# Depth of the weight staging ring in the attention phase

A Trainium2 kernel in raw Bass, reviewed for correctness before it was run.

## The reference

~~~python
import numpy as np
import jax
import jax.numpy as jnp
def _softmax(x, axis=-1):
    return jax.nn.softmax(x, axis=axis)
def _gelu(x):
    return jax.nn.gelu(x, approximate=True)
def _silu(x):
    return jax.nn.silu(x)
def _sigmoid(x):
    return jax.nn.sigmoid(x)
def _layernorm(x, axis=-1, eps=1e-05):
    m = jnp.mean(x, axis=axis, keepdims=True)
    v = jnp.var(x, axis=axis, keepdims=True)
    return (x - m) / jnp.sqrt(v + eps)
def _scatter_add(tgt, idx, src, axis=0):
    return tgt.at[idx].add(src)
def _segment_sum(src, seg, n):
    return jax.ops.segment_sum(src, seg, n)
kernel_name = 'mk_cond_resid_d4_seqx_r8_055f47'
def setup_inputs(seed: int=0):
    np.random.seed(seed)
    _w = jnp.asarray
    def _rec_inputs():
        import jax
        import jax.numpy as jnp
        _rk = jax.random.key(seed)
        x = 7.22e-05 + 1 * jax.random.normal(jax.random.fold_in(_rk, 1), (8, 128, 512), jnp.float32)
        _lenS = 128 - jax.random.randint(jax.random.fold_in(_rk, 7), (8,), 0, max(1, 128 // 4) + 1, jnp.int32)
        _lenS2 = 128 - jax.random.randint(jax.random.fold_in(_rk, 8), (8,), 0, max(1, 128 // 4) + 1, jnp.int32)
        itok_B_2_6 = jax.random.randint(jax.random.fold_in(_rk, 11), (8,), 2, 7, jnp.int32)
        itok_B_1_7 = jax.random.randint(jax.random.fold_in(_rk, 12), (8,), 1, 8, jnp.int32)
        itok_B_0_23 = jax.random.randint(jax.random.fold_in(_rk, 13), (8,), 0, 24, jnp.int32)
        itok_Bx16_0_63 = jax.random.randint(jax.random.fold_in(_rk, 14), (8, 16), 0, 64, jnp.int32)
        itok_B_207_1644 = jax.random.randint(jax.random.fold_in(_rk, 15), (8,), 207, 1645, jnp.int32)
        return (x, itok_B_2_6, itok_B_1_7, itok_B_0_23, itok_Bx16_0_63, itok_B_207_1644)
    x, itok_B_2_6, itok_B_1_7, itok_B_0_23, itok_Bx16_0_63, itok_B_207_1644 = _rec_inputs()
    def _L0_cond_setup():
        import jax, jax.numpy as jnp
        import numpy as np
        B, N, H, F = (4, 64, 512, 1376)
        L, R, RANK = (1, 16, 16)
        SCALE = 0.5
        key = jax.random.key(seed)
        ks = jax.random.split(key, 12)
        nrm = lambda k, shape, fan: jax.random.normal(k, shape, jnp.float32) * fan ** (-0.5)
        inp = {'x': jax.random.normal(ks[0], (B, N, H), jnp.float32), 'W_gate': nrm(ks[1], (F, H), H), 'W_up': nrm(ks[2], (F, H), H), 'W_down': nrm(ks[3], (H, F), F), 'A_gate': nrm(ks[4], (L, R, RANK, H), H), 'B_gate': nrm(ks[5], (L, R, F, RANK), RANK), 'A_up': nrm(ks[6], (L, R, RANK, H), H), 'B_up': nrm(ks[7], (L, R, F, RANK), RANK), 'A_down': nrm(ks[8], (L, R, RANK, F), F), 'B_down': nrm(ks[9], (L, R, H, RANK), RANK), 'lora_indices': jax.random.randint(ks[10], (B,), 0, R), 'layer_idx': 0}
        return inp
    _L0_cond_all = _L0_cond_setup()
    _L0_cond_in = {k: v for k, v in _L0_cond_all.items() if k in ('W_gate', 'W_up', 'W_down', 'A_gate', 'B_gate', 'A_up', 'B_up', 'A_down', 'B_down')}
    del _L0_cond_all
    def _L1_cond_setup():
        import jax, jax.numpy as jnp
        import numpy as np
        B, S, D_IN, D_OUT = (4, 256, 512, 512)
        N_ADAPTERS, MAX_RANK = (8, 16)
        key = jax.random.key(seed)
        ks = jax.random.split(key, 7)
        x = jax.random.normal(ks[0], (B, S, D_IN), dtype=jnp.float32)
        weight = jax.random.normal(ks[1], (D_OUT, D_IN), dtype=jnp.float32) * (1.0 / np.sqrt(D_IN))
        bias = jax.random.normal(ks[2], (D_OUT,), dtype=jnp.float32) * 0.01
        lora_a_weights = jax.random.normal(ks[3], (N_ADAPTERS, MAX_RANK, D_IN), dtype=jnp.float32) * (1.0 / np.sqrt(D_IN))
        lora_b_weights = jax.random.normal(ks[4], (N_ADAPTERS, D_OUT, MAX_RANK), dtype=jnp.float32) * 0.02
        scaling_factors = jax.random.uniform(ks[5], (N_ADAPTERS,), dtype=jnp.float32, minval=0.5, maxval=2.0)
        adapter_id = jax.random.randint(ks[6], (B,), 0, N_ADAPTERS, dtype=jnp.int64)
        return {'x': x, 'weight': weight, 'bias': bias, 'lora_a_weights': lora_a_weights, 'lora_b_weights': lora_b_weights, 'scaling_factors': scaling_factors, 'adapter_id': adapter_id}
    _L1_cond_all = _L1_cond_setup()
    _L1_cond_in = {k: v for k, v in _L1_cond_all.items() if k in ('weight', 'bias', 'lora_a_weights', 'lora_b_weights', 'scaling_factors')}
    del _L1_cond_all
    def _L2_cond_setup():
        import jax, jax.numpy as jnp
        import numpy as np
        R = 16
        ALPHA = 32
        SCALING = ALPHA / R
        SLOTS = 32
        IN_F = 512
        OUT_F = 512
        B, T = (8, 128)
        key = jax.random.key(seed)
        k1, k2, k3, k4, k5, k6 = jax.random.split(key, 6)
        x = jax.random.normal(k1, (B, T, IN_F), dtype=jnp.float32)
        adapter_mapping = jax.random.randint(k2, (B,), 0, SLOTS, dtype=jnp.int32)
        W = jax.random.normal(k3, (OUT_F, IN_F), dtype=jnp.float32) * 0.02
        b = jax.random.normal(k4, (OUT_F,), dtype=jnp.float32) * 0.02
        lora_As = jax.random.normal(k5, (SLOTS, IN_F, R), dtype=jnp.float32) * 0.02
        lora_Bs = jax.random.normal(k6, (SLOTS, R, OUT_F), dtype=jnp.float32) * 0.02
        return {'x': x, 'adapter_mapping': adapter_mapping, 'W': W, 'b': b, 'lora_As': lora_As, 'lora_Bs': lora_Bs}
    _L2_cond_all = _L2_cond_setup()
    _L2_cond_in = {k: v for k, v in _L2_cond_all.items() if k in ('W', 'b', 'lora_As', 'lora_Bs')}
    del _L2_cond_all
    def _L3_cond_setup():
        import jax, jax.numpy as jnp
        import numpy as np
        B, S, HID = (4, 128, 512)
        D, HQ, HK = (128, 32, 8)
        PAGES, PSIZE, NPP = (64, 32, 16)
        THETA = 10000.0
        EPS = 1e-06
        SCALE = 1.0 / float(np.sqrt(D))
        def _rmsnorm(t, w):
            var = jnp.mean(t * t, axis=-1, keepdims=True)
            return t * jax.lax.rsqrt(var + EPS) * w
        def _rope(t, pos):
            inv_freq = 1.0 / THETA ** (jnp.arange(0, D, 2, dtype=jnp.float32) / D)
            freqs = pos[..., None].astype(jnp.float32) * inv_freq
            cos = jnp.cos(freqs)[:, :, None, :]
            sin = jnp.sin(freqs)[:, :, None, :]
            t1, t2 = (t[..., :D // 2], t[..., D // 2:])
            return jnp.concatenate([t1 * cos - t2 * sin, t2 * cos + t1 * sin], axis=-1)
        key = jax.random.key(seed)
        ks = jax.random.split(key, 10)
        x = jax.random.normal(ks[0], (B, S, HID), jnp.float32)
        Wq = jax.random.normal(ks[1], (HQ * D, HID), jnp.float32) * 0.02
        Wk = jax.random.normal(ks[2], (HK * D, HID), jnp.float32) * 0.02
        Wv = jax.random.normal(ks[3], (HK * D, HID), jnp.float32) * 0.02
        Wo = jax.random.normal(ks[4], (HID, HQ * D), jnp.float32) * 0.02
        q_norm_w = jax.random.uniform(ks[5], (D,), jnp.float32)
        k_norm_w = jax.random.uniform(ks[6], (D,), jnp.float32)
        k_cache = jax.random.normal(ks[7], (PAGES, PSIZE, HK, D), jnp.float32)
        v_cache = jax.random.normal(ks[8], (PAGES, PSIZE, HK, D), jnp.float32)
        block_table = jnp.arange(B * NPP, dtype=jnp.int32).reshape(B, NPP)
        cache_seqlens = jax.random.randint(ks[9], (B,), 0, 475).astype(jnp.int32)
        return dict(x=x, Wq=Wq, Wk=Wk, Wv=Wv, Wo=Wo, q_norm_w=q_norm_w, k_norm_w=k_norm_w, k_cache=k_cache, v_cache=v_cache, block_table=block_table, cache_seqlens=cache_seqlens)
    _L3_cond_all = _L3_cond_setup()
    _L3_cond_in = {k: v for k, v in _L3_cond_all.items() if k in ('Wq', 'Wk', 'Wv', 'Wo', 'q_norm_w', 'k_norm_w', 'k_cache', 'v_cache')}
    del _L3_cond_all
    return {'x': x, 'itok_B_2_6': itok_B_2_6, 'itok_B_1_7': itok_B_1_7, 'itok_B_0_23': itok_B_0_23, 'itok_Bx16_0_63': itok_Bx16_0_63, 'itok_B_207_1644': itok_B_207_1644, 'L0_cond_W_gate': _L0_cond_in['W_gate'], 'L0_cond_W_up': _L0_cond_in['W_up'], 'L0_cond_W_down': _L0_cond_in['W_down'], 'L0_cond_A_gate': _L0_cond_in['A_gate'], 'L0_cond_B_gate': _L0_cond_in['B_gate'], 'L0_cond_A_up': _L0_cond_in['A_up'], 'L0_cond_B_up': _L0_cond_in['B_up'], 'L0_cond_A_down': _L0_cond_in['A_down'], 'L0_cond_B_down': _L0_cond_in['B_down'], 'L1_cond_weight': _L1_cond_in['weight'], 'L1_cond_bias': _L1_cond_in['bias'], 'L1_cond_lora_a_weights': _L1_cond_in['lora_a_weights'], 'L1_cond_lora_b_weights': _L1_cond_in['lora_b_weights'], 'L1_cond_scaling_factors': _L1_cond_in['scaling_factors'], 'L2_cond_W': _L2_cond_in['W'], 'L2_cond_b': _L2_cond_in['b'], 'L2_cond_lora_As': _L2_cond_in['lora_As'], 'L2_cond_lora_Bs': _L2_cond_in['lora_Bs'], 'L3_cond_Wq': _L3_cond_in['Wq'], 'L3_cond_Wk': _L3_cond_in['Wk'], 'L3_cond_Wv': _L3_cond_in['Wv'], 'L3_cond_Wo': _L3_cond_in['Wo'], 'L3_cond_q_norm_w': _L3_cond_in['q_norm_w'], 'L3_cond_k_norm_w': _L3_cond_in['k_norm_w'], 'L3_cond_k_cache': _L3_cond_in['k_cache'], 'L3_cond_v_cache': _L3_cond_in['v_cache']}
def reference(x, itok_B_2_6, itok_B_1_7, itok_B_0_23, itok_Bx16_0_63, itok_B_207_1644, L0_cond_W_gate, L0_cond_W_up, L0_cond_W_down, L0_cond_A_gate, L0_cond_B_gate, L0_cond_A_up, L0_cond_B_up, L0_cond_A_down, L0_cond_B_down, L1_cond_weight, L1_cond_bias, L1_cond_lora_a_weights, L1_cond_lora_b_weights, L1_cond_scaling_factors, L2_cond_W, L2_cond_b, L2_cond_lora_As, L2_cond_lora_Bs, L3_cond_Wq, L3_cond_Wk, L3_cond_Wv, L3_cond_Wo, L3_cond_q_norm_w, L3_cond_k_norm_w, L3_cond_k_cache, L3_cond_v_cache):
    import jax
    import jax.numpy as jnp
    def _L0_cond_ref(x, W_gate, W_up, W_down, A_gate, B_gate, A_up, B_up, A_down, B_down, lora_indices, layer_idx):
        import jax, jax.numpy as jnp
        import numpy as np
        B, N, H, F = (4, 64, 512, 1376)
        L, R, RANK = (1, 16, 16)
        SCALE = 0.5
        def lora_add(base, inp, A, B):
            Ab = A[layer_idx][lora_indices]
            Bb = B[layer_idx][lora_indices]
            t = jnp.einsum('bri,bni->bnr', Ab, inp)
            return base + jnp.einsum('bor,bnr->bno', Bb, t) * SCALE
        gate = lora_add(jnp.einsum('bnh,fh->bnf', x, W_gate), x, A_gate, B_gate)
        up = lora_add(jnp.einsum('bnh,fh->bnf', x, W_up), x, A_up, B_up)
        act = jax.nn.silu(gate) * up
        down = lora_add(jnp.einsum('bnf,hf->bnh', act, W_down), act, A_down, B_down)
        return down
    def _L1_cond_ref(x, weight, bias, lora_a_weights, lora_b_weights, scaling_factors, adapter_id):
        import jax, jax.numpy as jnp
        import numpy as np
        B, S, D_IN, D_OUT = (4, 256, 512, 512)
        N_ADAPTERS, MAX_RANK = (8, 16)
        base = jnp.einsum('bsi,oi->bso', x, weight) + bias
        a_sel = lora_a_weights[adapter_id]
        b_sel = lora_b_weights[adapter_id]
        scale = scaling_factors[adapter_id]
        low = jnp.einsum('bsi,bri->bsr', x, a_sel)
        delta = jnp.einsum('bsr,bor->bso', low, b_sel)
        return base + scale[:, None, None] * delta
    def _L2_cond_ref(x, adapter_mapping, W, b, lora_As, lora_Bs):
        import jax, jax.numpy as jnp
        import numpy as np
        R = 16
        ALPHA = 32
        SCALING = ALPHA / R
        SLOTS = 32
        IN_F = 512
        OUT_F = 512
        B, T = (8, 128)
        base_out = jnp.einsum('bti,oi->bto', x, W) + b
        A = lora_As[adapter_mapping]
        Bm = lora_Bs[adapter_mapping]
        lora_h = jnp.einsum('bti,bir->btr', x, A)
        lora_out = jnp.einsum('btr,bro->bto', lora_h, Bm)
        return base_out + lora_out * SCALING
    def _L3_cond_ref(x, Wq, Wk, Wv, Wo, q_norm_w, k_norm_w, k_cache, v_cache, block_table, cache_seqlens):
        import jax, jax.numpy as jnp
        import numpy as np
        B, S, HID = (4, 128, 512)
        D, HQ, HK = (128, 32, 8)
        PAGES, PSIZE, NPP = (64, 32, 16)
        THETA = 10000.0
        EPS = 1e-06
        SCALE = 1.0 / float(np.sqrt(D))
        def _rmsnorm(t, w):
            var = jnp.mean(t * t, axis=-1, keepdims=True)
            return t * jax.lax.rsqrt(var + EPS) * w
        def _rope(t, pos):
            inv_freq = 1.0 / THETA ** (jnp.arange(0, D, 2, dtype=jnp.float32) / D)
            freqs = pos[..., None].astype(jnp.float32) * inv_freq
            cos = jnp.cos(freqs)[:, :, None, :]
            sin = jnp.sin(freqs)[:, :, None, :]
            t1, t2 = (t[..., :D // 2], t[..., D // 2:])
            return jnp.concatenate([t1 * cos - t2 * sin, t2 * cos + t1 * sin], axis=-1)
        bsz, seqlen, _ = x.shape
        q = jnp.einsum('bsd,ed->bse', x, Wq).reshape(bsz, seqlen, HQ, D)
        k = jnp.einsum('bsd,ed->bse', x, Wk).reshape(bsz, seqlen, HK, D)
        v = jnp.einsum('bsd,ed->bse', x, Wv).reshape(bsz, seqlen, HK, D)
        q = _rmsnorm(q, q_norm_w)
        k = _rmsnorm(k, k_norm_w)
        pos = cache_seqlens[:, None] + jnp.arange(seqlen)[None, :]
        q = _rope(q, pos)
        k = _rope(k, pos)
        L = NPP * PSIZE
        kc = k_cache[block_table].reshape(bsz, L, HK, D)
        vc = v_cache[block_table].reshape(bsz, L, HK, D)
        k_all = jnp.concatenate([kc, k], axis=1)
        v_all = jnp.concatenate([vc, v], axis=1)
        valid_c = jnp.arange(L)[None, :] < cache_seqlens[:, None]
        valid = jnp.concatenate([valid_c, jnp.ones((bsz, seqlen), dtype=bool)], axis=1)
        rep = HQ // HK
        k_all = jnp.repeat(k_all, rep, axis=2)
        v_all = jnp.repeat(v_all, rep, axis=2)
        scores = jnp.einsum('bqhd,bkhd->bhqk', q, k_all) * SCALE
        scores = jnp.where(valid[:, None, None, :], scores, -1e+30)
        probs = jax.nn.softmax(scores, axis=-1)
        o = jnp.einsum('bhqk,bkhd->bqhd', probs, v_all)
        o = o.reshape(bsz, seqlen, HQ * D)
        return jnp.einsum('bse,de->bsd', o, Wo)
    x = x + _L0_cond_ref(x, L0_cond_W_gate, L0_cond_W_up, L0_cond_W_down, L0_cond_A_gate, L0_cond_B_gate, L0_cond_A_up, L0_cond_B_up, L0_cond_A_down, L0_cond_B_down, itok_B_2_6, 0)
    x = x + _L1_cond_ref(x, L1_cond_weight, L1_cond_bias, L1_cond_lora_a_weights, L1_cond_lora_b_weights, L1_cond_scaling_factors, itok_B_1_7)
    x = x + _L2_cond_ref(x, itok_B_0_23, L2_cond_W, L2_cond_b, L2_cond_lora_As, L2_cond_lora_Bs)
    x = x + _L3_cond_ref(x, L3_cond_Wq, L3_cond_Wk, L3_cond_Wv, L3_cond_Wo, L3_cond_q_norm_w, L3_cond_k_norm_w, L3_cond_k_cache, L3_cond_v_cache, itok_Bx16_0_63, itok_B_207_1644)
    return x
_drawn_inputs = setup_inputs
def setup_inputs(seed=0):
    import zlib
    import numpy as np
    out = dict(_drawn_inputs(seed))
    spreads = {}
    factors = {'L1_cond_bias': 8.0,
     'L1_cond_scaling_factors': 2.987,
     'L2_cond_b': 7.461,
     'L3_cond_Wq': 3.888,
     'L3_cond_Wk': 8.0,
     'L3_cond_Wv': 4.84,
     'L3_cond_q_norm_w': 6.765,
     'L3_cond_k_norm_w': 8.0,
     'L3_cond_k_cache': 4.065}
    for name, (base, spread) in spreads.items():
        noise = np.random.default_rng([zlib.crc32(name.encode()), seed]).standard_normal(out[name].shape)
        drawn = base * np.exp(spread * noise) if base else spread * noise
        out[name] = jnp.asarray(drawn.astype(out[name].dtype))
    for name, factor in factors.items():
        out[name] = (out[name] * factor).astype(out[name].dtype)
    return out
~~~

## The kernel before

This version passed the check below.

Parts that the change does not touch are left out, as marked.

~~~python
from contextlib import ExitStack
import numpy as np
import concourse.bass as bass
from concourse import mybir
F32 = mybir.dt.float32
F32R = mybir.dt.float32r
I32 = mybir.dt.int32
ALU = mybir.AluOpType
ACT = mybir.ActivationFunctionType
AX = mybir.AxisListType
P = 128
B, S, H = 8, 128, 512
KT = H // P
R = 16
F = 1376
FT = -(-F // P)
FP = FT * P
B_TILES = ((0, 3), (3, 7), (7, 11))
BLK = 4
NT = B * S
TB = BLK * S
D, HQ, HK = 128, 32, 8
REP = HQ // HK
PAGES, PSIZE, NPP = 64, 32, 16
L = NPP * PSIZE
LT = L // P
NK = L + S
JT = NK // P
G = 2
NPAIR = HK // G
HP = G * REP
NH = HP + G
SCALE0, SCALE2 = 0.5, 2.0
SCALE = 1.0 / float(np.sqrt(D))
THETA, EPS = 10000.0, 1e-6
NEG = -1e30
TWO_PI = 2.0 * np.pi
FIRST = 1
ROUND = 1.5 * 2.0 ** 23
NRING = 4
NCHUNK = 3 * KT + HP
PASSES = ((0, 0), (0, 1), (1, 0))
class Count:
    def __init__(self, sem, base=0):
        self.sem, self.base, self.n = sem, base, 0
    def inc(self, ins):
        self.n += 1
        return ins.then_inc(self.sem, 1)
    def value(self, back=0):
        return self.base + (self.n - back)
def build_program(nc, a):
    out = a["out"]
    x_scratch = nc.dram_tensor("x3_transposed", [B, P, 2 * KT * S], F32).ap()
    rope_scratch = nc.dram_tensor("rope_tables", [B, P, 4 * D], F32).ap()
    ctx = ExitStack()
    with ctx:
        def sem(name):
            return ctx.enter_context(nc.semaphore(name))
        def tensor(scope, name, shape, dt=F32):
            return scope.enter_context(nc.sbuf_tensor(name, shape, dt))
        bank = [ctx.enter_context(nc.psum_tensor(f"bank{i}", [P, 512], F32)) for i in range(2)]
        wide = [ctx.enter_context(nc.psum_tensor(f"wide{i}", [P, 1024], F32)) for i in range(2)]
        tail = [ctx.enter_context(nc.psum_tensor(f"tail{i}", [P, 512], F32)) for i in range(2)]
        ident = tensor(ctx, "ident", [P, P])
        lane = tensor(ctx, "lane", [P, 1], I32)
        lane_f = tensor(ctx, "lane_f", [P, 1])
        lane_part = tensor(ctx, "lane_part", [P, 4], I32)
        bits = tensor(ctx, "bits", [P, 4])
        hot32 = tensor(ctx, "hot32", [P, P // PSIZE])
        bit_hot = tensor(ctx, "bit_hot", [P, 2, 2])
        pair_mask = tensor(ctx, "pair_mask", [P, BLK])
        half_hot = tensor(ctx, "half_hot", [P, BLK])
        masks = tensor(ctx, "masks", [P, 4, BLK])
        adapters = tensor(ctx, "adapters", [P, 3, B], I32)
        seqlens = tensor(ctx, "seqlens", [P, B], I32)
        table = tensor(ctx, "table", [P, B, LT, P // PSIZE], I32)
        picked = tensor(ctx, "picked", [P, B * LT, P // PSIZE])
        pair_step = tensor(ctx, "pair_step", [P, 3, B // 2])
        own_pair = tensor(ctx, "own_pair", [P, 3, B // 2])
        half_step = tensor(ctx, "half_step", [P, 3, 2])
        own_half = tensor(ctx, "own_half", [P, 3, 2])
        row_pair = tensor(ctx, "row_pair", [P, B // 2], I32)
        row_half = tensor(ctx, "row_half", [P, 3, 2], I32)
        slot_half = tensor(ctx, "slot_half", [P, 2], I32)
        row_kv = tensor(ctx, "row_kv", [P, B * LT], I32)
        kv_f = tensor(ctx, "kv_f", [P, B * LT])
        scale1 = tensor(ctx, "scale1", [P, 2])
        prime = tensor(ctx, "prime", [P, 20])
        seq_f = tensor(ctx, "seq_f", [P, B])
        w012 = ExitStack()
        with ExitStack() as before_act:
            tensor(before_act, "before_a_hl", [P, 5 * NT])
            a_hl = tensor(before_act, "a_hl", [P, 2 * KT, B // 2, 4, 2 * R], F32R)
        arena = tensor(w012, "arena", [P, FT * NT])
        act = arena[:, :].rearrange("p (j n) -> p j n", j=FT)
        s_const = sem("constants_made")
        s_small = sem("adapters_loaded")
        s_cache = sem("lengths_and_table_loaded")
        s_rows = sem("rows_ready")
        s_kvrows = sem("cache_rows_ready")
        s_scale = sem("scale_gathered")
        s_dve = sem("dve_step")
        xT = tensor(w012, "xT", [P, KT, NT])
        xh = tensor(w012, "xh", [P, 2, KT, NT], F32R)
        w_raw = tensor(w012, "w_raw012", [P, 4, H])
        wT = tensor(w012, "wT", [P, 2, 2, 2, KT, P], F32R)
        NB = [4 * (e - f) * 2 * P for f, e in B_TILES]
        with ExitStack() as gathered:
            b_raw = [tensor(gathered, f"b_raw{i}", [P, 4, n // 4]) for i, n in enumerate(NB)]
        with ExitStack() as split:
            b_hl = [tensor(split, f"b_hl{i}", [P, 4, n // 4], F32R) for i, n in enumerate(NB)]
        with ExitStack() as weights:
            wd_rest = tensor(weights, "wd_rest", [P, FT - 2, 2, H], F32R)
            bd_hl = tensor(weights, "bd_hl", [P, 2, 2, H], F32R)
        with ExitStack() as layers:
            w1_hl = tensor(layers, "w1_hl", [P, 2, KT, H], F32R)
            w2_hl = tensor(layers, "w2_hl", [P, 2, KT, H], F32R)
        with ExitStack() as tokens:
            x_tok = tensor(tokens, "x_tokens", [P, B, H])
        tensor(w012, "big_space", [P, sum(NB)])
        t_hl = tensor(w012, "t_hl", [P, 2, NT], F32R)
        tm = tensor(w012, "tm", [P, 2, TB])
        silu = tensor(w012, "silu", [P, 2, TB])
        with ExitStack() as down_a:
            ad_hl = tensor(down_a, "ad_hl", [P, FT, 2, P], F32R)
        with ExitStack() as trig:
            trig_in = tensor(trig, "trig_in", [P, 2, B, D // 2])
            trig_out = tensor(trig, "trig_out", [P, 2, B, D // 2])
            normw = tensor(trig, "normw", [P, 2, D])
            freq = tensor(trig, "freq", [P, D // 2])
        tensor(w012, "ad_space", [P, FT * 2 * P])
        with ExitStack() as first:
            a_raw = tensor(first, "a_raw", [P, B, 2 * KT * R])
        with ExitStack() as ring:
            act_hl = tensor(ring, "act_hl", [P, 2, 2, TB], F32R)
        tensor(w012, "act_space", [P, 4 * TB])
        ad_raw = tensor(w012, "ad_raw", [P, B, FT * R])
        a1_hl = tensor(w012, "a1_hl", [P, 2, KT, P], F32R)
        pos = tensor(w012, "pos", [P, B])
        bias1 = tensor(w012, "bias1", [P, KT])
        bias2 = tensor(w012, "bias2", [P, KT])
        w012.close()
        def flat(t, names):
            return t.rearrange(f"p {names} -> p ({names})")
        w_gu = flat(w_raw[:, :, :], "s h").rearrange("p (s w k c) -> p s w k c", s=2, w=2, k=KT)
        wd_first = flat(wT[:, 1], "w i k c").rearrange("p (t i h) -> p t i h", t=2, i=2)
        b1_hl, b2_hl = (flat(wT[:, i], "w i k c").rearrange("p (c i h) -> p c i h", c=2, i=2) for i in range(2))
        a2_hl = flat(act_hl[:, 0], "i n").rearrange("p (c k m) -> p c k m", c=2, k=KT)
        th = flat(t_hl[:, :, :], "w n").rearrange("p (c i n) -> p c i n", c=2, i=2)
        rows_raw = flat(ad_raw[:, :, :], "b n")[:, 0:2 * H].rearrange("p (c h) -> p c h", c=2)
        a12_raw = [silu[:, i, :].rearrange("p (b k r) -> p b k r", b=B, k=KT) for i in range(2)]
        rope_all = arena[:, 0:B * 4 * D].rearrange("p (b i j d) -> p b i j d", b=B, i=2, j=2)
        s_in = sem("norm_weights_loaded")
        s_trig = sem("angles_ready")
        s_sincos = sem("sines_ready")
        s_ropemade = sem("rope_tables_made")
        s_ropest = sem("rope_tables_stored")
        s_init = sem("out_started")
        s_bias = sem("biases_loaded")
        s_x = [sem(f"x_piece{i}_loaded") for i in range(2 * KT)]
        s_xhi0 = sem("x_high_part_ready")
        s_xlo0 = sem("x_low_part_ready")
        s_wr = [sem(f"gate_up_tile_loaded{i}") for i in range(2)]
        s_wup = sem("first_up_tile_loaded")
        s_warm = sem("scalar_engine_began")
        s_whi0 = sem("gate_up_tile_high_part_ready")
        s_wlo0 = sem("gate_up_tile_low_part_ready")
        s_main = sem("gate_up_tile_used")
        s_araw = sem("gate_up_a_loaded")
        s_ahi = sem("gate_up_a_high_part_ready")
        s_alo = sem("gate_up_a_low_part_ready")
        s_braw = [sem(f"gate_up_b_gathered{i}") for i in range(len(B_TILES))]
        s_bpart = sem("gate_up_b_third_rounded")
        s_bhi = sem("gate_up_b_high_part_ready")
        s_blo = sem("gate_up_b_low_part_ready")
        s_ta = sem("gate_up_a_rows_full")
        s_tm = sem("gate_up_a_rows_masked")
        s_thi = sem("gate_up_a_rows_high_part_ready")
        s_tlo = sem("gate_up_a_rows_low_part_ready")
        s_gu = sem("gate_up_full")
        s_si = sem("silu_ready")
        s_act = sem("act_ready")
        s_adraw = sem("down_a_loaded")
        s_adhi = sem("down_a_high_part_ready")
        s_adlo = sem("down_a_low_part_ready")
        s_wdr = [sem(f"down_tile_loaded{i}") for i in range(4)]
        s_wdhi = sem("down_tile_high_part_ready")
        s_wdlo = sem("down_tile_low_part_ready")
        s_acthi = sem("act_high_part_ready")
        s_actlo = sem("act_low_part_ready")
        s_d = sem("down_tile_used")
        s_rraw = [sem(f"{n}_rows_gathered") for n in ("down_b", "b1", "b2")]
        s_rhi = sem("b_rows_high_part_ready")
        s_rlo = sem("b_rows_low_part_ready")
        s_a12 = [sem(f"a{i}_loaded") for i in (1, 2)]
        s_a12hi = sem("a_high_part_ready")
        s_a12lo = sem("a_low_part_ready")
        s_w12 = [sem(f"w{i}_loaded") for i in (1, 2)]
        s_w12hi = sem("layer_weights_high_part_ready")
        s_w12lo = sem("layer_weights_low_part_ready")
        s_tf = sem("a_rows_full")
        s_mask = sem("a_rows_masked")
        s_thih = sem("a_rows_high_part_ready")
        s_tloh = sem("a_rows_low_part_ready")
        s_grp = sem("layer_out_full")
        s_x1 = sem("x_updated")
        s_xh = sem("x_updated_high_part")
        s_xl = sem("x_updated_low_part")
        s_xs = sem("x_stored")
        s_tok = sem("x_tokens_ready")
        m_full = [sem(f"tokens_transposed{i}") for i in range(2)]
        m_free = [sem(f"tokens_copied{i}") for i in range(2)]
        def half(c):
            return slice(c * TB, (c + 1) * TB)
        def gate_up_place(j, c, w):
            if j % 2:
                return wide[c][:, w * TB:(w + 1) * TB]
            return (bank, tail)[c][w][:, :]
        QUARTERS = [wide[0][:, 0:TB], wide[0][:, TB:2 * TB], wide[1][:, 0:TB], wide[1][:, TB:2 * TB], bank[0][:, :], bank[1][:, :]]
        def quarter(stage, h):
            return QUARTERS[(stage * KT + h) % len(QUARTERS)]
        TOKENS = [wide[0][:, i * TB:(i + 1) * TB] for i in range(2)]
        def wd_hl(j):
            return wd_first[:, j] if j < 2 else wd_rest[:, j - 2]
        def wd_slot(j):
            return (j + 2) % 4
        B_STEPS = [(i, q) for i in range(len(B_TILES)) for q in range(B // 2)]
        def b_chunk(j):
            i = [j < e for _, e in B_TILES].index(True)
            return i, j - B_TILES[i][0]
        def in_samples(t):
            return t.rearrange("p (s n) -> p s n", s=BLK)
        with nc.Block() as block:
            @block.sync
            def _(sp):
                def load_x(c):
                    for k in range(KT):
                        sp.dma_start(xT[:, k, half(c)], a["x_in"][:, k, half(c)]).then_inc(s_x[c * KT + k], 16)
                def load_gate_up(j):
                    sp.dma_start(flat(w_gu[:, j % 2], "w k c"), a["w_gate_up"][j].rearrange("p w k c -> p (w k c)")).then_inc(s_wr[j % 2], 16)
# ... lines 241 to 886 left out
def build_attention(nc, a, ctx, tensor, sem, bank, wide, tail, ident, seq_f, table, row_kv, prime, s_ropest, s_xs, s_init, x_scratch, rope_scratch, out):
    QW = HP * D
    woT = tensor(ctx, "woT", [P, 2, HP, H], F32R)
    pr = tensor(ctx, "pr", [P, HP, NK])
    w_ring = tensor(ctx, "w_ring", [P, NRING, H])
    prT = tensor(ctx, "prT", [P, 2, JT, REP * S], F32R)
    wkvT = tensor(ctx, "wkvT", [P, 2, KT, 2 * G * D], F32R)
# ... lines 894 to 932 left out
    s_step = sem("dve_step3")
    s_wl = [sem(f"weight_chunk_loaded{i}") for i in range(NRING)]
    s_whi = sem("weight_chunk_high_part_ready")
    s_wlo = sem("weight_chunk_low_part_ready")
# ... lines 937 to 964 left out
    LATE = 2
    SOON = HP - LATE
    FRONT, BACK = (3, 3), (1, 0)
    NHIGH = 3
    NSTEP = 22
    TURN = [FRONT[i] + BACK[i] for i in range(2)]
# ... lines 971 to 1002 left out
    with nc.Block() as block:
        @block.gpsimd
        def _(pool):
# ... lines 1006 to 1015 left out
            NCARRY = 6 * B
# ... lines 1017 to 1074 left out
            START = 10
# ... lines 1076 to 1093 left out
        def _(sp):
# ... lines 1095 to 1102 left out
            def load_weights(pair, first, end):
                for i in range(first, end):
                    before = chunks_done(pair, i - NRING + 1)
                    if not isinstance(pair, int) or i >= NRING:
                        sp.wait_ge(s_wlo, before)
                    chunk = a["pair_weights"][pair * NCHUNK + i] if isinstance(pair, int) else a["pair_weights"][bass.ds(pair * NCHUNK + i, 1)].rearrange("o p n -> (o p) n")
                    sp.dma_start(w_ring[:, i % NRING, :], chunk).then_inc(s_wl[i % NRING], 16)
            load_weights(0, 0, 3 * KT)
            load_keys(0, 0, 0)
# ... lines 1112 to 1121 left out
        def _(pe):
            def turn(pair, b, before, front, back, extra, projected, ahead):
# ... lines 1124 to 1128 left out
                NPROD = KT * len(PASSES)
                AHEAD = [0] + [1 + 3 * h for h in range(HP - 1)] + [2 * NPROD]
                AHEAD_NEXT = [0] * 4 + [NPROD // 3 * i for i in range(1, HP - 3)] + [2 * NPROD]
# ... lines 1132 to 1263 left out
        def _(act):
            ac = nc.scalar
            def high_weights(pair, i):
                act.wait_ge(s_wl[i % NRING], pair * (16 * NCHUNK // NRING) + 16 * (i // NRING + 1))
                ac.copy(weight_place(i, 0), w_ring[:, i % NRING, :]).then_inc(s_whi, 1)
            def turn(pair, b, before, front, back, extra, projected, ahead):
                n, u = unit(pair, b), unit(pair, b - 1)
# ... lines 1271 to 1363 left out
        def _(dve):
            v = nc.vector
            half = D // 2
            def low_weights(pair, i):
                dve.wait_ge(s_whi, chunks_done(pair, i + 1))
                v.tensor_tensor(weight_place(i, 1), w_ring[:, i % NRING, :], weight_place(i, 0), ALU.subtract).then_inc(s_wlo, 1)
            def turn(pair, b, before, front, back, extra, projected, ahead):
                n, u = unit(pair, b), unit(pair, b - 1)
# ... lines 1372 to 1489 left out
_NAMES = ["itok_B_2_6", "itok_B_1_7", "itok_B_0_23", "itok_Bx16_0_63", "itok_B_207_1644",
# ... lines 1491 to 1528 left out
def kernel(**inputs):
# ... lines 1530 to 1533 left out
    args = {n: nc.dram_tensor(n, v.shape, mybir.dt.from_np(v.dtype), kind="ExternalInput").ap() for n, v in arrays.items()}
    args["out"] = nc.dram_tensor("out", [B, S, H], F32, kind="ExternalOutput").ap()
# ... lines 1536 to 1539 left out
~~~

## The change

The attention phase streams each head pair's Q/K/V and output weights through a staging ring in SBUF. ScalarE rounds each chunk to its high part and VectorE makes the low part. The change deepens the ring from four slots to eight, so that SP can issue up to eight weight loads ahead of the split and hide more DMA latency. The ring tensor, the per-slot load semaphores and the reuse waits are all derived from `NRING`.

~~~diff
--- before.py
+++ after.py
@@ -36,9 +36,9 @@
 NEG = -1e30
 TWO_PI = 2.0 * np.pi
 FIRST = 1
 ROUND = 1.5 * 2.0 ** 23
-NRING = 4
+NRING = 8
 NCHUNK = 3 * KT + HP
 PASSES = ((0, 0), (0, 1), (1, 0))
 class Count:
     def __init__(self, sem, base=0):
~~~

## The check

The check is the build for the chip, then a run in the instruction-level simulator with its race detector on. The run must end, and the outputs must be finite and agree with the reference within bounds. The ways it can end:

A. it passes
B. a data race: two accesses to the same memory (SBUF, PSUM or DRAM) that nothing orders, a PSUM bank conflict among them
C. a semaphore race: a wait that different increments can meet, or an increment or clear that is not ordered with a wait and can change what the wait sees
D. deadlock or hang: instructions wait on each other for ever, whether the build finds the cycle, the simulator stops, or the run times out
E. NaN or inf turns up in an output or on the way
F. wrong values: finite, but they differ from the reference by more than the check allows
G. a read of memory that was never written or still holds another tile's data, or an access out of bounds
H. the build refuses the kernel: no space, an operand or instruction that the hardware rules do not allow, or a check of the builder such as low-precision accumulation
I. the chip stops the program with an error

## The review, before the run

`HP` is 8 and `KT` is 4, so `NCHUNK = 3 * KT + HP` is 20 chunks per pair, with `NPAIR` 4. The old depth of 4 divides 20. The new depth of 8 does not.

**SBUF space (first gate).** `w_ring = tensor(ctx, "w_ring", [P, NRING, H])` grows from 8 KiB to 16 KiB per partition. The SBUF page of the Trainium skill gives about 208 KiB usable per partition.
- The earlier phase comes to about 207 KiB: `arena` 44, `xh` 32, `big_space` 44, `xT` 16, `wT` 16 and the rest. That code is packed almost to the limit, but `w012.close()` frees it, so the growth does not touch it.
- The visible attention tensors are `woT` 32, `pr` 20, `w_ring` 16, `prT` 20 and `wkvT` 16, or 104 KiB.
- Hidden but needed are Q weights in high and low parts (32) and the `x_scratch` tile (4 per buffer). So are rope tables (2 per buffer), gathered K and V (8 per buffer), split K and V (10 each per buffer), split Q and outputs (8 each), and norm/rope scratch (5 or more).
- With modest double buffering the old total lands at roughly 194 to 208 KiB.
- Spilling x and the rope tables to DRAM also suggests little room. Eight more KiB probably does not fit, though the hidden allocations keep this from being certain.

**Load counts against waits, if it builds.** ScalarE waits with `pair * (16 * NCHUNK // NRING) + 16 * (i // NRING + 1)`. The per-pair base is now 40.
- Slots 0 to 3 receive three loads per pair, which is 48. Slots 4 to 7 receive two, which is 32. No slot receives 40.
- Pair 0 has base 0, so its waits are right.
- Pair 1, chunk 4 waits for 40 + 16 = 56 on `s_wl[4]`. After that chunk's load the semaphore holds 32 + 16 = 48.
- The next increment on that slot is chunk 12 of pair 1. SP loads it only after `chunks_done(pair, 12 - 8 + 1)`, which needs the low part of chunk 4.
- VectorE's `low_weights` waits for `s_whi`, which ScalarE has not given. The cycle is closed: a certain hang in pair 1 unless something fails earlier.
- On slots 0 to 3 the base is too small, so from pair 2 a wait could be met by the previous pair: chunk 0 wants 96, already reached at the end of pair 1.

**Slot reuse across pairs.** The slot is `i % NRING`, restarted for each pair.
- Chunk 0 of pair 1 overwrites slot 0, last used by chunk 16 of pair 0. It needs 17 chunks done.
- Its wait is `chunks_done(pair, i - NRING + 1)`, that is 20 - 7 = 13 done. Chunks 16 to 19 are not covered by it.
- If SP issues the next pair's loads soon after the output weights, this is a data race, and two loads can be in flight on one semaphore. Later key loads in SP's order may close the gap through their own waits; those lines are not shown.

**Checked and found safe.**
- Within one pair, chunk i reuses the slot of chunk i - 8 after i - 7 chunks are done, which is exact.
- The first eight loads of pair 0 need no wait.
- `s_wl` gains four semaphores.
- Shapes, dtypes and the high/low arithmetic are unchanged. `w_ring[:, i % NRING, :]` stays in bounds and is written before it is read in pair 0.

The least trusted place is the `w_ring` allocation, because it is met at build. Next is the truncated `16 * NCHUNK // NRING`, which cannot work with eight slots even if memory suffices. Passing is practically excluded.

Chances: A 0.01, B 0.06, C 0.07, D 0.31, E 0.01, F 0.02, G 0.01, H 0.50, I 0.01.
Forecast: H.

## The result

The version failed with a semaphore race.

~~~text
SemaphoreRace: Activation (I-6312) waits for semaphore $198 weight_chunk_loaded0 >= 56, which can be met part-way through SP (I-3800) (incremented it to 64): on hardware the wait may pass before all of it has landed.
~~~

## Why

The fault is `NRING = 8` together with ScalarE's wait, which assumes that `NRING` divides `NCHUNK`:

`act.wait_ge(s_wl[i % NRING], pair * (16 * NCHUNK // NRING) + 16 * (i // NRING + 1))`

`NCHUNK = 3 * KT + HP` is 20. At depth 4, every slot takes five loads per pair. Each load adds 16, so the base `16 * NCHUNK // NRING` is 80, exactly what a slot gains. At depth 8, the slot index `i % NRING` still restarts with each pair. Slots 0 to 3 then take three loads per pair (+48) and slots 4 to 7 take two (+32). The base is 320 // 8 = 40, the average, which no slot gains.

The message follows from slot 0:

- In pair 0, chunks 0, 8 and 16 raise `weight_chunk_loaded0` to 16, 32 and 48. The base is 0 and the waits are 16, 32 and 48, all exact.
- In pair 1, the load of chunk 0 is the fourth on this slot and takes the semaphore from 48 to 64.
- ScalarE's wait for that chunk is 1 * 40 + 16 = 56.

Only pair 1 with `i // NRING` equal to 0 makes the formula give 56, and on slot 0 that is chunk 0. So the refused wait belongs to that chunk, and the SP increment to 64 is its load. A threshold of 56 lies halfway through that load's sixteen increments, so `ac.copy(weight_place(i, 0), w_ring[:, i % NRING, :])` could start before all of the chunk is in the slot.

The same formula gives chunks 1 to 3 of pair 1 a threshold of 56 against 64. On slots 4 to 7 it is too high: chunk 4 wants 56 where its load brings the semaphore only to 48. By the lines shown this would hang. SP's `load_weights` for chunk 12, the next load on that slot, waits on `s_wlo` for chunk 4. VectorE's `low_weights` for chunk 4 waits for `s_whi`, which ScalarE gives only after its own wait. The check stopped earlier, so this is not run.

No repair is shown. The one-line change back to `NRING = 4` restores the version that passed. To keep a deeper ring, the smallest change is `NRING = 5` (not run). Five divides 20, so every slot takes four loads and the base is 64. If `chunks_done`, whose body is left out, counts `NCHUNK` chunks for each earlier pair, the reuse wait `chunks_done(pair, i - NRING + 1)` is then also right over the pair boundary: chunk 0 waits for 16 chunks of the previous pair, and the last user of slot 0 is chunk 15. Its ring is smaller than the one that was built here. Both values remove the mismatch itself and do not merely quiet the checker.

Keeping eight slots, with the slot index restarting at each pair, calls for these corrections (not run):

- The wait base must be the slot's own count, 48 or 32.
- The reuse wait must also be corrected, unless another wait covers it. On the same reading of `chunks_done`, it lets chunk 0 of the next pair overwrite slot 0 after 20 - 7 = 13 chunks are done, but that slot's last user is chunk 16, which needs 17. Chunks 1 to 3 fall short by four in the same way.

Correcting the base alone would leave that second gap open, unless another wait covers it. Whether one does is not settled, since most of SP's program and the body of `chunks_done` are left out. The growth of `w_ring` is not the cause: the build comes first in the check, and the failure reported is a semaphore race.

## On a chip

Yes, it would do harm: the DMA page of the Trainium skill says that up to 16 engines raise the semaphore separately and that an intermediate value does not tell which bytes have landed, so ScalarE could round a slot that still partly holds the previous pair's weights. If the run got past that, the wait for 56 on slot 4, where only 48 can arrive, would hang it; this rests on the code's arithmetic and is not run.

## The review in hindsight

The review named the cause, "the truncated `16 * NCHUNK // NRING`, which cannot work with eight slots", but chose H and gave C only 0.07. The word "truncated" is wrong: 320 // 8 is exactly 40, and the fault is that no slot gains 40 per pair.

Two steps went wrong. The forecast rested on sizes marked "Hidden but needed" and "modest double buffering", which were assumed; the build took the larger ring. Certain arithmetic on visible lines was ranked below that estimate.

Within the arithmetic, the review took pair 1 at chunk 4 and called it "a certain hang in pair 1 unless something fails earlier". For slots 0 to 3 it wrote "from pair 2 a wait could be met by the previous pair". It had the base of 40 and the 48 that slot 0 gains, but did not put chunk 0 of pair 1 through the formula. That gives 56, strictly between 48 and 64. Chunk 0 has the lower index and its load can be issued, so its threshold can be met half-way through a load before chunk 4 can block. A DMA wait that is not a multiple of 16, on a semaphore raised in sixteens from zero, points to case C where a load that the waiting engine has not yet waited for carries the semaphore past it, and to a hang where the semaphore stops below it.

Its hang and cross-pair reuse arithmetic agrees with the visible lines, though neither came up in the run.

## What to carry to other kernels

When a ring's depth changes, check that it divides the number of items per outer trip wherever the slot index restarts with the trip and the wait base is items divided by depth. Compute the threshold for each slot's first item of the second trip and compare it with that slot's real count. A DMA wait should equal the count that its own load brings the semaphore to, which is a full multiple of 16 on a semaphore that starts at zero; a value between two multiples can be met before the data has landed, and so can a multiple that is too low or one short of the total on a semaphore that two loads in flight share. Check the slot-reuse wait over the same trip boundary as a separate step.
